# A change to a kernel

A Trainium2 kernel in raw Bass. Each change is traced through the code before it is run; then its result is given, and at the end why.

## The inputs

The reference program's inputs, by name, type and shape:

~~~text
x: float32 [12500, 32]
src: int32 [412500]
dst: int32 [412500]
edge_type_86: int32 [412500]
L0_gnn_attn_w: float32 [64]
L1_gnn_weight: float32 [16, 32, 32]
L1_gnn_w_comp: float32 [86, 16]
L1_gnn_self_loop_weight: float32 [32, 32]
L1_gnn_A1_w: float32 [32, 32]
L1_gnn_A1_b: float32 [32]
L1_gnn_A2_w: float32 [32, 32]
L1_gnn_A2_b: float32 [32]
L1_gnn_rel_emb: float32 [86, 32]
~~~

## The kernel

This version passes the check below. Parts that the changes do not touch are left out, as marked.

~~~python
from contextlib import ExitStack
import concourse.bass as bass
from concourse import mybir
fp32 = mybir.dt.float32
bf16 = mybir.dt.bfloat16
u32 = mybir.dt.uint32
ALU = mybir.AluOpType
ACT = mybir.ActivationFunctionType
AX = mybir.AxisListType
P = 128
N, D, E = 12500, 32, 412500
RELS, BASES = 86, 16
J = 98
NP = P * J
K = 62
GROUPS = 52
T = K * GROUPS
EP = P * T
EB = 512
NEB = EP // EB
SB = 14
SH = SB // 2
PAIRS = GROUPS // 2
F0 = D + 2
W0 = D + 3
RP = RELS // 2
HD = D // 2
W1 = D + 1 + HD
CN = 2 * D + RELS
JC = 2 * GROUPS
CHUNKS = 7
TB = 3
JQ = J // CHUNKS
WC = RELS * D + CN
PB = 512 // D
BIG = 1.0e38
FAR = 4.0e6
SLOPE = 0.01
EPS = 1e-5
assert E <= EP and T * (P - 1) < E and N <= NP and EP % EB == 0 and J % SB == 0
class Order:
    def __init__(self, engine, sem):
        self.engine, self.sem, self.base, self.count, self.per = engine, sem, 0, 0, None
    def done(self, ins):
        ins.then_inc(self.sem, 1)
        self.count += 1
        self.engine.wait_ge(self.sem, self.base + self.count)
    def enter(self, iteration, per):
        self.start, self.per = self.count, per
        self.base, self.count = self.start + iteration * per, 0
    def leave(self, iterations):
        assert self.count == self.per, (self.count, self.per)
        self.base, self.count = 0, self.start + iterations * self.per
def build(nc, x, src, dst, etype, attn_w, weight, w_comp, self_w, a1_w, a1_b, a2_w, a2_b, rel_emb, out):
    def dram(name, shape, dt=fp32):
        return nc.dram_tensor(name, shape, dt, kind="Internal").ap()
# ... lines 57 to 71 left out
    with ExitStack() as ctx:
        def sb(name, shape, dt=fp32):
            return ctx.enter_context(nc.sbuf_tensor(name, shape, dt))
        def sem(name):
            return ctx.enter_context(nc.semaphore(name))
        cont = sb("same_dst_as_before", [P, T])
        sdst_e = sb("dst_score_of_edge", [P, JC * D])
        curr = sdst_e[:, :].rearrange("p (j c) -> p j c", c=D)
# ... lines 80 to 95 left out
        wself = sb("self_loop_weights", [D, D])
        wattn = sb("attention_weights", [P, 2 * D])
        ident = sb("identity", [P, P])
# ... lines 99 to 111 left out
        idx = sb("edge_row_index", [P, 2, K], u32)
# ... lines 113 to 116 left out
        prev, cnt, full, thr, cbase, cedge, y0init, mnew, mcar, e1, e2, cneg = (one[:, i:i + 1] for i in range(12))
        ylast = sb("last_y_hat", [P, D])
        odd = sb("even_odd", [P, 2, 2 * K])
# ... lines 120 to 123 left out
        AW = 25800
        arena = sb("arena", [P, AW])
        def view(at, shape, dt=None):
            n = 1
            for s in shape:
# ... lines 129 to 139 left out
        place_at = [0]
        def take(shape, dt=None):
            v = view(place_at[0], shape, dt)
            n = 1
            for size in shape:
                n *= size
            place_at[0] += n
            return v
        srci, eti, dsti, dstf = (view(i * T, [T], dt) for i, dt in enumerate((u32, u32, u32, None)))
        samples = view(4 * T, [NEB])
        junk = sdst_e[:, 0:T]
        blocks = view(4 * T + NEB, [SB, EB])
        par = view(4 * T + NEB, [T, 2])
        rowi = eti
        z0 = view(0, [T])
        place_at[0] = 0
        g0 = view(4 * T + NEB + SB * EB, [2, K, F0])
        r0 = take([2, K, W0])
        b0 = take([K, D + 1])
        e0 = take([K])
        el0 = take([K])
        neg0 = take([K])
        tm0 = take([K])
        m0 = take([2, K + 1])
        d0 = take([2 * K])
        x0 = take([2 * K])
        ct = take([3 * P])
        cy = take([P])
        cn = take([P])
        cd = take([2 * P])
        cf = take([P])
        tb = view(0, [TB, RP * 2, W1])
        place_at[0] = TB * RELS * W1
        hsp = take([J + 1, P], bf16)
        hT = take([TB, P], bf16)
        xs = take([TB, D])
        xc = zeros[:, 0:JQ * D].rearrange("p (j c) -> p j c", c=D)
        sq = zeros[:, JQ * D:2 * JQ * D].rearrange("p (j c) -> p j c", c=D)
        place_at[0] = 0
        g1 = take([2, K, 2 * W1])
        z1 = take([2, K, D])
        m1 = take([K, 2, D])
        r1 = take([2, K, D])
        lg = take([K])
        th = take([K])
        av = take([K])
        aw = take([K, 2])
        pr = h[:, :, :].rearrange("p j c -> p (j c)")[:, 0:K * 2 * (HD + 1)].rearrange(
            "p (k a c) -> p k a c", a=2, c=HD + 1)
        ms = agg[:, :, :].rearrange("p j c -> p (j c)")[:, 0:K * D].rearrange("p (k c) -> p k c", c=D)
        cs = take([2, D])
        cT = take([2, P])
        ct1 = take([2 * P])
        cn1 = take([P])
        ps = ctx.enter_context(nc.psum_tensor("ps", [P, 8, 512], fp32))
        s_in = sem("s_in")
        s_x = sem("s_x")
        s_w = sem("s_w")
        s_pool_init = sem("s_pool_init")
        s_set = sem("s_set")
        s_v = sem("s_v")
        s_dstf = sem("s_dstf")
        s_dst_d = sem("s_dst_d")
        s_prev = sem("s_prev")
        s_last_d = sem("s_last_d")
# ... lines 205 to 222 left out
        s_zero1_d = sem("s_zero1_d")
        s_z0_d = sem("s_z0_d")
        s_z0 = sem("s_z0")
        s_y0init = sem("s_y0init")
        s_idx0 = [sem(f"s_idx0_{i}") for i in range(2)]
        s_g0 = [sem(f"s_g0_{i}") for i in range(2)]
        s_g0_free = sem("s_g0_free")
        s_d0 = sem("s_d0")
        s_x0 = sem("s_x0")
        s_r0 = sem("s_r0")
        s_r0_d = [sem(f"s_r0_d{i}") for i in range(2)]
        s_r0_free = sem("s_r0_free")
        s_cin = sem("s_cin")
        s_ct = sem("s_ct")
        s_cd = sem("s_cd")
        s_cx = sem("s_cx")
        s_cback = sem("s_cback")
        s_cb = sem("s_cb")
        s_crow = sem("s_crow")
# ... lines 242 to 263 left out
        s_yhat_d = sem("s_yhat_d")
        s_z1_d = sem("s_z1_d")
        s_yinit = sem("s_yinit")
        s_idx1 = [sem(f"s_idx1_{i}") for i in range(2)]
        s_g1 = [sem(f"s_g1_{i}") for i in range(2)]
        s_g1_free = sem("s_g1_free")
        s_z1 = [sem(f"s_z1_{i}") for i in range(2)]
        s_odd = [sem(f"s_odd{i}") for i in range(2)]
        s_lg = sem("s_lg")
        s_th = sem("s_th")
        s_r1 = sem("s_r1")
        s_r1_d = [sem(f"s_r1_d{i}") for i in range(2)]
        s_r1_free = sem("s_r1_free")
        s_cs = sem("s_cs")
        s_ctp = sem("s_ctp")
        s_cT = sem("s_cT")
        s_cmm = sem("s_cmm")
        s_curr = sem("s_curr")
        s_agg1 = [sem(f"s_agg1_{i}") for i in range(J // JQ)]
        s_out = sem("s_out")
        s_out_d = sem("s_out_d")
        SEG = -(-J // CHUNKS // TB) * TB
        SEGS = [SEG] * (CHUNKS - 1) + [J - SEG * (CHUNKS - 1)]
# ... lines 287 to 290 left out
        def edges(ap, lo, hi):
            return ap[lo * T:hi * T].rearrange("(p t) -> p t", t=T)
        def nodes(ap, lo, hi):
            return ap[lo * J:hi * J, :].rearrange("(p j) c -> p j c", j=J)
        def spread(ap, shape):
            return ap.unsqueeze(len(ap.shape)).to_broadcast(shape)
        block = ctx.enter_context(nc.Block())
        @block.sync
        def _(sp):
# ... lines 300 to 315 left out
            for b in range(2):
                sp.dma_start(idx[:, b, :], src_c[:, b * K:(b + 1) * K]).then_inc(s_idx0[b], 16)
            sp.wait_ge(s_feat0, 1)
            sp.dma_start(feat0_d.rearrange("(p j) c -> p j c", j=J), agg[:, :, 0:F0]).then_inc(s_feat0_d, 16)
# ... lines 320 to 325 left out
            sp.dma_start(prev[1:P, :], dst_chunks[0:P - 1, T - 1:T],
                         allow_slow_non_contiguous=True).then_inc(s_prev, 16)
            sp.dma_start(last_d.rearrange("(k c) -> k c", c=1),
                         dst_d.rearrange("(k e) c -> k (e c)", e=EB)[:, EB - 1:EB],
                         allow_slow_non_contiguous=True).then_inc(s_last_d, 16)
            sp.wait_ge(s_last_d, 16)
            sp.dma_start(samples, last_d.partition_broadcast(P)).then_inc(s_samples, 16)
# ... lines 333 to 339 left out
            sp.dma_start(a1b[:, D:D + 1], a1_b.rearrange("(a b) -> a b", b=1)).then_inc(s_w, 16)
            sp.dma_start(wself[:, :], self_w).then_inc(s_w, 16)
            for i, (w, bias) in enumerate(((a1_w, a1_b), (a2_w, a2_b))):
                at = RELS * D + i * D
# ... lines 344 to 364 left out
            sp.wait_ge(s_end_d, 32)
            sp.dma_start(start[:, :], end_d[0:NP].rearrange("(p j) -> p j", j=J)).then_inc(s_start, 16)
            row_c = row_d.rearrange("(p t) c -> p (t c)", t=T)
            sp.wait_ge(s_z0_d, 16 * J)
            sp.dma_start(z0, z0_d.rearrange("(p t) c -> p (t c)", t=T)).then_inc(s_z0, 16)
            z1_h = z1_d.rearrange("(p k t) c -> p k (t c)", p=P, t=K // 2)
            r0_c = r0_d.rearrange("(p t) c -> p t c", t=T)
            def store0(b, g, turn):
                sp.wait_ge(s_r0, g + 1)
                sp.dma_start(r0_c[:, bass.ds(g * K, K), :], r0[:, b, :, :]).then_inc(s_r0_d[b], 16)
                sp.wait_ge(s_r0_d[b], 16 * turn)
                sp.sem_inc(s_r0_free, 1)
                sp.dma_start(z1_h[:, bass.ds(g * 2, 2), :], zeros[:, :].unsqueeze(1).to_broadcast([P, 2, K * D // 2])) \
                    .then_inc(s_zero1_d, 16)
            with sp.Fori(0, PAIRS - 1) as it:
                for b in range(2):
                    store0(b, 2 * it + b, it + 1)
                    sp.dma_start(idx[:, b, :], src_c[:, bass.ds((2 * it + b + 2) * K, K)]).then_inc(s_idx0[b], 16)
            for b in range(2):
                store0(b, GROUPS - 2 + b, PAIRS)
            for b in range(2):
                sp.wait_ge(s_g0[b], 16 * K * PAIRS)
                sp.dma_start(idx[:, b, :], row_c[:, b * K:(b + 1) * K]).then_inc(s_idx1[b], 16)
            t_j = table_d.rearrange("(p j r) c -> p j (r c)", j=J, r=RP)
            def store_table(b, n):
                sp.wait_ge(s_ev_act, 6 * n + 12)
                sp.wait_ge(s_ev_dve, 4 * n + 8)
                sp.dma_start(t_j[:, bass.ds(n, 1), :].rearrange("p a c -> p (a c)"),
                             tb[:, b, :, :].rearrange("p r c -> p (r c)")).then_inc(s_tb[b], 16)
            store_table(0, 0)
# ... lines 395 to 408 left out
            def load1(b, at):
                sp.dma_start(z1[:, b, :, :], z1_c[:, bass.ds(at, K), :]).then_inc(s_z1[b], 16)
            def load_odd(b, at):
                sp.dma_start(odd[:, b, :], odd_c[:, bass.ds(at * 2, 2 * K)]).then_inc(s_odd[b], 16)
            def store1(b, g, turn):
                sp.wait_ge(s_r1, g + 1)
                sp.dma_start(r1_c[:, bass.ds(g * K, K), :], r1[:, b, :, :]).then_inc(s_r1_d[b], 16)
                sp.wait_ge(s_r1_d[b], 16 * turn)
                sp.sem_inc(s_r1_free, 1)
            for b in range(2):
                load1(b, b * K)
                load_odd(b, b * K)
            with sp.Fori(0, PAIRS - 1) as it:
                for b in range(2):
                    sp.wait_ge(s_g1[b], 16 * K * (it + 1))
                    sp.dma_start(idx[:, b, :], row_c[:, bass.ds((2 * it + b + 2) * K, K)]).then_inc(s_idx1[b], 16)
                    sp.wait_ge(s_lg, 2 * it + b + 1)
                    load1(b, (2 * it + b + 2) * K)
                    store1(b, 2 * it + b, it + 1)
                    load_odd(b, (2 * it + b + 2) * K)
            for b in range(2):
                store1(b, GROUPS - 2 + b, PAIRS)
            stores = 0
            for q in range(J // JQ):
                sp.wait_ge(s_out, q + 1)
                at = slice(q * JQ, (q + 1) * JQ)
# ... lines 435 to 443 left out
            sp.wait_ge(s_out_d, stores * 16)
            sp.wait_ge(s_zero1_d, 16 * GROUPS)
            sp.wait_ge(s_feat0_d, 16)
            sp.wait_ge(s_sdst_d, 16)
# ... lines 448 to 451 left out
        def _(pool):
            def gather(tile, table, index, done):
                pool.indirect_dma_start(tile, None, table, bass.IndirectOffsetOnAxis(ap=index, axis=0)) \
                    .then_inc(done, 16)
            pool.iota(nid_u[:, :], [[1, J]], base=0, channel_multiplier=J).then_inc(s_pool_init, 1)
            pool.iota(cbase_u[:, :], [[0, 1]], base=0, channel_multiplier=T).then_inc(s_pool_init, 1)
            pool.memset(ident[:, :], 0.0).then_inc(s_pool_init, 1)
            pool.wait_ge(s_pool_init, 3)
            pool.affine_select(out=ident[:, :], in_=ident[:, :], compare_op=ALU.not_equal, fill=1.0,
# ... lines 461 to 482 left out
            with pool.Fori(1, PAIRS) as it:
                for b in range(2):
# ... lines 485 to 487 left out
                    for k in range(K):
                        gather(g0[:, b, k, :], feat0_d, idx[:, b, k:k + 1], s_g0[b])
            def fix(rows, width, all_stored, turn):
                pool.wait_ge(all_stored, GROUPS + 2)
                gather(crow[:, 0:width], rows, cedge_u[:, 0:1], s_crow)
                pool.wait_ge(s_cfix, turn)
                pool.indirect_dma_start(rows, bass.IndirectOffsetOnAxis(ap=cedge_u[:, 0:1], axis=0),
                                        cfix[:, 0:width], None).then_inc(s_cfix_d, 16)
                pool.wait_ge(s_cfix_d, 16 * turn)
            fix(r0_d, W0, s_r0_free, 1)
            for j in range(J):
                gather(agg[:, j, :], r0_d, last[:, j:j + 1], s_agg0[j // JQ])
            pool.wait_ge(s_zero1_d, 16 * GROUPS)
            for j in range(J):
                if j == SEG * (CHUNKS - 2):
# ... lines 503 to 523 left out
        def _(act):
            act.wait_ge(s_sqrt_in, 1)
            act.activation(curr[:, 0:J, :], agg[:, :, 0:D], ACT.Square).then_inc(s_sq, 1)
            act.wait_ge(s_sqrt_in, 2)
            act.activation(rstd[:, :], small[:, :], ACT.Sqrt).then_inc(s_sqrt, 1)
            act.wait_ge(s_pool_init, 4)
            act.activation(identb[:, :], ident[:, :], ACT.Copy).then_inc(s_identb, 1)
            act.wait_ge(s_wps, 1)
            per = 5
            for q in range(0, D, per):
                n = min(per, D - q)
                act.activation(wall[0:D, 0:RELS * D].rearrange("i (r o) -> i o r", o=D)[:, q:q + n, :],
                               ps[0:D, q // per, 0:n * RELS].rearrange("i (o r) -> i o r", r=RELS),
                               ACT.Copy).then_inc(s_wrel, 1)
            act.activation(wall[:, RELS * D + 2 * D:WC], ps[0:D + 1, 7, 0:RELS], ACT.Copy).then_inc(s_wrel, 1)
            with act.Fori(0, GROUPS) as g:
                act.wait_ge(s_d0, g + 1)
                act.activation(x0, d0, ACT.Exp).then_inc(s_x0, 1)
            act.wait_ge(s_cd, 1)
            act.activation(cd[0:D + 1, :], cd[0:D + 1, :], ACT.Exp).then_inc(s_cx, 1)
            act.wait_ge(s_ce, 1)
            act.activation(one[:, 9:11], one[:, 9:11], ACT.Exp).then_inc(s_cex, 1)
            def root(c):
                at = slice(c * JQ, (c + 1) * JQ)
                act.wait_ge(s_sqrt_in, 3 + c)
                act.activation(rstd[:, at], small[:, at], ACT.Sqrt).then_inc(s_sqrt, 1)
            root(0)
            root(1)
            act.sem_inc(s_ev_act, 6)
            def take_transposed(b):
                act.activation(hT[:, b, :], ps[:, 7, 0:2 * P], ACT.Copy).then_inc(s_hT, 1)
            act.wait_ge(s_tp, 1)
            take_transposed(0)
            def slot(n, b):
                act.wait_ge(s_tp, n + 2)
                act.wait_ge(s_pnode, n + 1)
                take_transposed((b + 1) % TB)
                act.wait_ge(s_tb_free, n + 1)
                for q in (0, 2, 4):
                    act.wait_ge(s_pbank, 6 * n + q + 1)
                    act.activation(tb[:, b, q * PB:(q + 1) * PB, 0:D],
                                   ps[:, q, :].rearrange("p (r c) -> p r c", c=D),
                                   ACT.Copy).then_inc(s_ev_act, 1)
                act.wait_ge(s_pnode, n + 2)
                act.activation(xs[:, b, :], ps[:, 6, 0:D], ACT.Copy).then_inc(s_ev_act, 1)
                act.activation(tb[:, b, :, D], ps[:, 6, 2 * D:CN], ACT.Copy).then_inc(s_ev_act, 1)
                act.activation(yhat[:, bass.ds(n, 1), :].rearrange("p a c -> p (a c)"), ps[:, 6, D:2 * D],
                               ACT.Copy).then_inc(s_ev_act, 1)
            for c in range(CHUNKS):
                if 1 <= c < CHUNKS - 1:
                    root(c + 1)
                if c == CHUNKS - 2:
                    act.wait_ge(s_h1, CHUNKS)
                    act.dma_start(h1_d.rearrange("(p j) c -> p j c", j=J), h[:, :, :]).then_inc(s_h1_d, 16)
                with act.Fori(0, SEGS[c] // TB) as it:
                    for u in range(TB):
                        slot(SEG * c + TB * it + u, u)
                for u in range(SEGS[c] % TB):
                    slot(SEG * c + SEGS[c] // TB * TB + u, u)
            act.wait_ge(s_hl, 16 * J)
            with act.Fori(0, GROUPS) as g:
                act.wait_ge(s_lg, g + 1)
                act.activation(th, lg, ACT.Tanh, scale=float(D) ** -0.5).then_inc(s_th, 1)
                for i in range(2):
                    act.activation(cs[:, i, :], curr[:, bass.ds(2 * g + i, 1), :].rearrange("p a c -> p (a c)"),
                                   ACT.Copy).then_inc(s_cs, 1)
                act.wait_ge(s_ctp, g + 1)
                act.activation(cT[0:D, :, :].rearrange("c i p -> c (i p)"), ps[0:D, 4, 0:2 * P],
                               ACT.Copy).then_inc(s_cT, 1)
                act.wait_ge(s_cmm, g + 1)
                act.nop(nofuse=True)
                act.activation(curr[:, bass.ds(2 * g, 2), :].rearrange("p a c -> p (a c)"), ps[:, 5, 0:2 * D],
                               ACT.Copy).then_inc(s_curr, 1)
        @block.tensor
        def _(pe):
            pe.wait_ge(s_w, 160)
            bas = basis.rearrange("b (i o) -> b i o", o=D)
            for q in range(D):
                nc.tensor.matmul(ps[0:D, q // 5, q % 5 * RELS:(q % 5 + 1) * RELS], bas[:, :, q], comp_t[:, :],
                                 start=True, stop=True)
            nc.tensor.matmul(ps[0:D + 1, 7, 0:RELS], a1b[:, :], rel_t[:, :], start=True, stop=True) \
                .then_inc(s_wps, 1)
            pe.wait_ge(s_pool_init, 4)
            pe.wait_ge(s_wrel, 8)
            pe.wait_ge(s_cin, 1)
            for i in range(3):
                ins = nc.tensor.transpose(ps[0:D + 1, 0, i * P:(i + 1) * P], cin[:, i, :], ident[:, :])
            ins.then_inc(s_ct, 1)
            pe.wait_ge(s_cback, 1)
            nc.tensor.transpose(ps[:, 1, 0:D + 1], cn[0:D + 1, :], ident[0:D + 1, 0:D + 1])
            nc.tensor.transpose(ps[:, 1, D + 1:2 * D + 2], cy[0:D + 1, :], ident[0:D + 1, 0:D + 1]) \
                .then_inc(s_cb, 1)
            pe.wait_ge(s_h1, 1)
            pe.wait_ge(s_identb, 1)
            pe.wait_ge(s_wplaced, 9 * 16)
            def transpose_slot(n):
                parts = hsp[:, bass.ds(n, 1), :].rearrange("p a c -> p (a c)")
                for i in range(2):
                    ins = nc.tensor.matmul(ps[:, 7, i * P:(i + 1) * P], parts[:, i * P:(i + 1) * P], identb[:, :],
                                           start=True, stop=True)
                ins.then_inc(s_tp, 1)
            transpose_slot(0)
            pe.nop(nofuse=True).then_inc(s_pnode, 1)
            def slot(n, b):
                pe.wait_ge(s_hT, n + 1)
                pe.nop(nofuse=True)
                transpose_slot(n + 1)
                for q in range(6):
                    if q % 2 == 0:
                        pe.wait_ge(s_ev_act, 6 * n + q // 2 + 1)
                    else:
                        pe.wait_ge(s_ev_dve, 4 * n + q // 2 + 1)
                    cols = min(PB, RELS - q * PB) * D
                    at = slice(q * 512, q * 512 + cols)
                    nc.tensor.matmul(ps[:, q, 0:cols], hT[:, b, 0:P], wa[:, at], start=True, stop=False)
                    nc.tensor.matmul(ps[:, q, 0:cols], hT[:, b, P:2 * P], wb[:, at], start=False, stop=True) \
                        .then_inc(s_pbank, 1)
                pe.wait_ge(s_ev_act, 6 * n + 6)
                at = slice(RELS * D, WC)
                nc.tensor.matmul(ps[:, 6, 0:CN], hT[:, b, 0:P], wa[:, at], start=True, stop=False)
                nc.tensor.matmul(ps[:, 6, 0:CN], hT[:, b, P:2 * P], wb[:, at], start=False, stop=False)
                nc.tensor.matmul(ps[:, 6, 0:CN], ones3[:, :], wbias[:, :], start=False, stop=True) \
                    .then_inc(s_pnode, 1)
            for c in range(CHUNKS):
                pe.wait_ge(s_h1, min(c + 2, CHUNKS))
                with pe.Fori(0, SEGS[c] // TB) as it:
                    for u in range(TB):
                        slot(SEG * c + TB * it + u, u)
                for u in range(SEGS[c] % TB):
                    slot(SEG * c + SEGS[c] // TB * TB + u, u)
            with pe.Fori(0, GROUPS) as g:
                pe.wait_ge(s_cs, 2 * g + 2)
                for i in range(2):
                    ins = nc.tensor.transpose(ps[0:D, 4, i * P:(i + 1) * P], cs[:, i, :], ident[:, :])
                ins.then_inc(s_ctp, 1)
                pe.wait_ge(s_cT, g + 1)
                for i in range(2):
                    ins = nc.tensor.matmul(ps[:, 5, i * D:(i + 1) * D], cT[0:D, i, :], wself[:, :],
                                           start=True, stop=True)
                ins.then_inc(s_cmm, 1)
            pe.wait_ge(s_cin, 2)
            for i in range(2):
                ins = nc.tensor.transpose(ps[0:D, 0, i * P:(i + 1) * P], cin[:, i, 0:D], ident[:, :])
            ins.then_inc(s_ct, 1)
            pe.wait_ge(s_cback, 2)
            nc.tensor.transpose(ps[:, 1, 0:D], cn1[0:D, :], ident[0:D, 0:D]).then_inc(s_cb, 1)
        @block.vector
        def _(v):
            order = Order(v, s_v)
            done = order.done
            pad = e_rest
            v.memset(xt[:, :, :], 0.0)
# ... lines 676 to 686 left out
            roots = [0]
            def layer_norm(at, count, xc, sq, to, square=None):
                sm, wide = small[:, at], [P, count, D]
                done(v.tensor_reduce(sm, xt[:, at, :], AX.X, ALU.add))
# ... lines 691 to 694 left out
                else:
                    v.tensor_tensor(xc, xt[:, at, :], spread(sm, wide), ALU.add).then_inc(s_sqrt_in, 1)
                    v.wait_ge(square, 1)
                done(v.tensor_reduce(sm, sq, AX.X, ALU.add))
# ... lines 699 to 707 left out
            def weighted(half):
                w = wattn[:, half * D:(half + 1) * D].unsqueeze(1).to_broadcast([P, J, D])
                done(v.tensor_tensor(sq0, h0, w, ALU.mult))
# ... lines 711 to 749 left out
            for q in range(J // SH):
                v.wait_ge(s_blk[q % 2], 16 * SH * (q // 2 + 1))
                for i in range(SH):
                    j = q * SH + i
                    ins = v.tensor_scalar(junk[:, 0:EB], blocks[:, j % SB, :], nid[:, j:j + 1], None, ALU.is_le,
                                          ALU.add, accum_out=ccnt[:, j:j + 1])
                    if i < SH - 1:
                        done(ins)
                ins.then_inc(s_blk_used, 1)
                v.wait_ge(s_blk_used, q + 1)
            v.scalar_tensor_tensor(out=end[:, :], in0=kcnt[:, :], scalar=float(EB), in1=ccnt[:, :], op0=ALU.mult,
                                   op1=ALU.add).then_inc(s_end, 1)
            v.wait_ge(s_start, 16)
            done(v.tensor_tensor(nonempty[:, :], start[:, :], end[:, :], ALU.is_lt))
            done(v.tensor_scalar(kcnt[:, :], nonempty[:, :], -FAR, FAR, ALU.mult, ALU.add))
            v.tensor_tensor(scat[:, :], start[:, :], kcnt[:, :], ALU.add)
            v.tensor_scalar(last[:, :], end[:, :], -1.0, 0.0, ALU.add, ALU.max).then_inc(s_nodeidx, 1)
            v.wait_ge(s_z0, 16)
            v.wait_ge(s_y0init, 16)
            v.wait_ge(s_nodeidx, 1)
            done(v.tensor_tensor_scan(sdst_e[:, 0:T], cont[:, :], z0, y0init, ALU.mult, ALU.add))
            v.memset(m0[:, 1, K:K + 1], -BIG).then_inc(s_g0_free, 2)
            v.memset(r0[:, 1, K - 1:K, :], 0.0).then_inc(s_r0_free, 2)
            v.wait_ge(s_r0_free, 2)
            with v.Fori(0, PAIRS) as it:
                order.enter(it, 10)
                for b in range(2):
                    g = 2 * it + b
                    at = bass.ds(g * K, K)
                    v.wait_ge(s_g0[b], 16 * K * (it + 1))
                    v.tensor_scalar(neg0, cont[:, at], BIG, -BIG, ALU.mult, ALU.add)
                    done(v.tensor_tensor(e0, g0[:, b, :, D + 1], sdst_e[:, at], ALU.add))
                    done(v.scalar_tensor_tensor(out=el0, in0=e0, scalar=SLOPE, in1=e0, op0=ALU.mult, op1=ALU.max))
                    v.tensor_copy(m0[:, b, 0:1], m0[:, 1 - b, K:K + 1])
                    done(v.tensor_tensor_scan(m0[:, b, 1:K + 1], neg0, el0, m0[:, 1 - b, K:K + 1], ALU.add, ALU.max))
                    v.tensor_tensor(d0[:, K:2 * K], el0, m0[:, b, 1:K + 1], ALU.subtract)
                    done(v.tensor_tensor(tm0, m0[:, b, 0:K], neg0, ALU.add))
                    v.tensor_tensor(d0[:, 0:K], tm0, m0[:, b, 1:K + 1], ALU.subtract).then_inc(s_d0, 1)
                    v.wait_ge(s_x0, g + 1)
                    v.tensor_tensor(b0, g0[:, b, :, 0:D + 1], spread(x0[:, K:2 * K], [P, K, D + 1]), ALU.mult) \
                        .then_inc(s_g0_free, 1)
                    v.wait_ge(s_g0_free, g + 3)
                    v.wait_ge(s_r0_free, g + 1)
                    v.tensor_copy(r0[:, b, :, D + 2], idx[:, b, :])
                    done(v.tensor_copy(r0[:, b, :, D + 1], m0[:, b, 1:K + 1]))
                    for c in range(D + 1):
                        ins = v.tensor_tensor_scan(r0[:, b, :, c], x0[:, 0:K], b0[:, :, c],
                                                   r0[:, 1 - b, K - 1, c:c + 1], ALU.mult, ALU.add)
                    ins.then_inc(s_r0, 1)
                    v.wait_ge(s_r0, g + 1)
                order.leave(PAIRS)
            F, C = D + 1, P - 1
            tail = r0[:, 1, K - 1, :]
            v.tensor_copy(cin[:, 0, :], tail[:, 0:F])
            v.tensor_copy(cin[:, 1, :], tail[:, F:F + 1].to_broadcast([P, F]))
            v.tensor_scalar(cin[:, 2, :], thr.to_broadcast([P, F]), BIG, -BIG, ALU.mult, ALU.add).then_inc(s_cin, 1)
            v.tensor_scalar(cneg, cont[:, 0:1], BIG, -BIG, ALU.mult, ALU.add)
            v.memset(cd[0:F, :], 0.0)
            v.memset(cy[0:F, 0:1], -BIG)
            v.memset(cn[0:F, 0:1], 0.0)
            v.wait_ge(s_ct, 1)
            done(v.tensor_copy(ct[0:F, :], ps[0:F, 0, 0:3 * P]))
            sums, maxs, negs = (ct[0:F, i * P:i * P + C] for i in range(3))
            done(v.tensor_tensor_scan(cy[0:F, 1:P], negs, maxs, -BIG, ALU.add, ALU.max))
            done(v.tensor_tensor(cf[0:F, 0:C], cy[0:F, 0:C], negs, ALU.add))
            v.tensor_tensor(cd[0:F, 0:C], cf[0:F, 0:C], cy[0:F, 1:P], ALU.subtract)
# ... lines 816 to 834 left out
            v.memset(hsp[:, J, :], 0.0)
            v.wait_ge(s_zero1_d, 16 * GROUPS)
            def finish(q):
                at, wide = slice(q * JQ, (q + 1) * JQ), [P, JQ, D]
# ... lines 839 to 846 left out
                def place(first, count, part):
                    return v.tensor_copy(blocks8[:, :, first:first + count, :],
                                         part.unsqueeze(2).to_broadcast([P, JQ, count, D]))
# ... lines 850 to 859 left out
            def slot(n, b):
                v.wait_ge(s_tb_free, n + 1)
                for q in (1, 3, 5):
                    rels = min(PB, RELS - q * PB)
                    v.wait_ge(s_pbank, 6 * n + q + 1)
                    v.tensor_copy(tb[:, b, q * PB:q * PB + rels, 0:D],
                                  ps[:, q, 0:rels * D].rearrange("p (r c) -> p r c", c=D)).then_inc(s_ev_dve, 1)
                v.wait_ge(s_ev_act, 6 * n + 10)
                v.tensor_copy(tb[:, b, :, D + 1:W1].rearrange("p (r a) c -> p r a c", a=2),
                              xs[:, b, :].rearrange("p (a c) -> p a c", a=2).unsqueeze(1)
                              .to_broadcast([P, RP, 2, HD])).then_inc(s_ev_dve, 1)
            for c in range(CHUNKS):
                if 1 <= c < CHUNKS - 1:
                    finish(c + 1)
                with v.Fori(0, SEGS[c] // TB) as it:
                    for u in range(TB):
                        slot(SEG * c + TB * it + u, u)
                for u in range(SEGS[c] % TB):
                    slot(SEG * c + SEGS[c] // TB * TB + u, u)
            v.wait_ge(s_yinit, 16)
            v.memset(av, 0.0).then_inc(s_g1_free, 2)
            v.memset(r1[:, 1, K - 1:K, :], 0.0).then_inc(s_r1_free, 2)
            v.wait_ge(s_r1_free, 2)
            v.wait_ge(s_g1_free, 2)
            with v.Fori(0, PAIRS) as it:
                order.enter(it, 10)
                for b in range(2):
                    g = 2 * it + b
                    at = bass.ds(g * K, K)
                    v.wait_ge(s_z1[b], 16 * (it + 1))
                    for c in range(D):
                        ins = v.tensor_tensor_scan(z1[:, b, :, c], cont[:, at], z1[:, b, :, c], ylast[:, c:c + 1],
                                                   ALU.mult, ALU.add)
                    done(ins)
                    v.tensor_copy(ylast[:, :], z1[:, b, K - 1, :])
                    v.wait_ge(s_g1[b], 16 * K * (it + 1))
                    v.wait_ge(s_odd[b], 16 * (it + 1))
                    rows = g1[:, b, :, :].rearrange("p k (a c) -> p k a c", a=2)
                    which = odd[:, b, :].rearrange("p (k a) -> p k a", a=2)
                    v.tensor_tensor(pr[:, :, :, HD], rows[:, :, :, D], which, ALU.mult)
                    done(v.tensor_tensor(pr[:, :, :, 0:HD], rows[:, :, :, D + 1:W1],
                                         z1[:, b, :, :].rearrange("p k (a c) -> p k a c", a=2), ALU.mult))
                    v.tensor_reduce(lg, pr.rearrange("p k a c -> p k (a c)"), AX.X, ALU.add).then_inc(s_lg, 1)
                    v.wait_ge(s_th, g + 1)
                    done(v.tensor_scalar(av, th, 0.0, None, ALU.max))
                    done(v.tensor_tensor(aw, which, spread(av, [P, K, 2]), ALU.mult))
                    v.tensor_tensor(m1, rows[:, :, :, 0:D], spread(aw, [P, K, 2, D]), ALU.mult) \
                        .then_inc(s_g1_free, 1)
                    v.wait_ge(s_g1_free, g + 3)
                    done(v.tensor_tensor(ms, m1[:, :, 0, :], m1[:, :, 1, :], ALU.add))
                    v.wait_ge(s_r1_free, g + 1)
                    for c in range(D):
                        ins = v.tensor_tensor_scan(r1[:, b, :, c], cont[:, at], ms[:, :, c],
                                                   r1[:, 1 - b, K - 1, c:c + 1], ALU.mult, ALU.add)
                    ins.then_inc(s_r1, 1)
                    v.wait_ge(s_r1, g + 1)
                order.leave(PAIRS)
            v.tensor_copy(cin[:, 0, 0:D], r1[:, 1, K - 1, :])
            v.tensor_copy(cin[:, 1, 0:D], thr.to_broadcast([P, D])).then_inc(s_cin, 1)
            v.memset(cn1[0:D, 0:1], 0.0)
            v.wait_ge(s_ct, 2)
            done(v.tensor_copy(ct1[0:D, :], ps[0:D, 0, 0:2 * P]))
            v.tensor_tensor_scan(cn1[0:D, 1:P], ct1[0:D, P:P + C], ct1[0:D, 0:C], 0.0, ALU.mult, ALU.add) \
                .then_inc(s_cback, 1)
            v.wait_ge(s_cb, 2)
            done(v.tensor_copy(cnb[:, 0, 0:D], ps[:, 1, 0:D]))
            v.wait_ge(s_crow, 32)
            v.scalar_tensor_tensor(out=cfix[:, 0:D], in0=cnb[:, 0, 0:D], scalar=cont[:, 0:1], in1=crow[:, 0:D],
                                   op0=ALU.mult, op1=ALU.add).then_inc(s_cfix, 1)
            v.wait_ge(s_curr, GROUPS)
            for q in range(J // JQ):
                at = slice(q * JQ, (q + 1) * JQ)
# ... lines 932 to 934 left out
                v.scalar_tensor_tensor(out=xt[:, at, :], in0=yhat[:, at, :], scalar=0.0, in1=xt[:, at, :],
                                       op0=ALU.max, op1=ALU.add).then_inc(s_out, 1)
INPUTS = ["x", "src", "dst", "edge_type_86", "L0_gnn_attn_w", "L1_gnn_weight", "L1_gnn_w_comp",
          "L1_gnn_self_loop_weight", "L1_gnn_A1_w", "L1_gnn_A1_b", "L1_gnn_A2_w", "L1_gnn_A2_b", "L1_gnn_rel_emb"]
def kernel(**inputs):
# ... lines 940 to 944 left out
    for name in INPUTS:
        a = np.ascontiguousarray(inputs[name])
        arrays[f"in_{name}"] = a
        args.append(nc.dram_tensor(f"in_{name}", a.shape, mybir.dt.from_np(a.dtype), kind="ExternalInput").ap())
    args.append(nc.dram_tensor("out_0", (N, D), fp32, kind="ExternalOutput").ap())
# ... lines 950 to 953 left out
~~~

## The check

Each version is built for the chip and then run in the instruction-level simulator with its race detector on. The run must end, and the outputs must be finite and agree with the reference within bounds. A version can fail by a data race, a semaphore race, a deadlock, NaN or inf, wrong values, a read of memory that it has not written, or a refusal by the build. The simulator fills memory that was never written with NaN and refuses most reads of bytes that still belong to an earlier tile.

## Change 1, to the kernel above

~~~diff
--- before.py
+++ after.py
@@ -160,9 +160,7 @@
         el0 = take([K])
         neg0 = take([K])
         tm0 = take([K])
-        m0 = take([2, K + 1])
         d0 = take([2 * K])
-        x0 = take([2 * K])
         ct = take([3 * P])
         cy = take([P])
         cn = take([P])
@@ -178,12 +176,10 @@
         place_at[0] = 0
         g1 = take([2, K, 2 * W1])
         z1 = take([2, K, D])
-        m1 = take([K, 2, D])
+        m1e = take([K, D])
         r1 = take([2, K, D])
         lg = take([K])
-        th = take([K])
         av = take([K])
-        aw = take([K, 2])
         pr = h[:, :, :].rearrange("p j c -> p (j c)")[:, 0:K * 2 * (HD + 1)].rearrange(
             "p (k a c) -> p k a c", a=2, c=HD + 1)
         ms = agg[:, :, :].rearrange("p j c -> p (j c)")[:, 0:K * D].rearrange("p (k c) -> p k c", c=D)
@@ -192,6 +188,16 @@
         ct1 = take([2 * P])
         cn1 = take([P])
         ps = ctx.enter_context(nc.psum_tensor("ps", [P, 8, 512], fp32))
+        sdp = [ps[:, i, 0:K] for i in range(2)]
+        x0 = ps[:, 2, 0:2 * K]
+        neg0p, slope0 = (ps[:, 3, i * K:(i + 1) * K] for i in range(2))
+        m0 = ps[:, 3, 2 * K:4 * K + 2].rearrange("p (a k) -> p a k", a=2)
+        z1p = ps[:, 0:4, :].rearrange("p b (k c) -> p (b k) c", c=D)[:, 0:K, :]
+        m1o = z1p
+        contp = [ps[:, 4 + i, 0:K] for i in range(2)]
+        oddp = [ps[:, 4 + i, K:3 * K] for i in range(2)]
+        aw = ps[:, 6, 0:2 * K].rearrange("p (k a) -> p k a", a=2)
+        th = ps[:, 6, 2 * K:3 * K]
         s_in = sem("s_in")
         s_x = sem("s_x")
         s_w = sem("s_w")
@@ -229,6 +235,9 @@
         s_g0_free = sem("s_g0_free")
         s_d0 = sem("s_d0")
         s_x0 = sem("s_x0")
+        s_sde = sem("s_sde")
+        s_sdp = sem("s_sdp")
+        s_rx = sem("s_rx")
         s_r0 = sem("s_r0")
         s_r0_d = [sem(f"s_r0_d{i}") for i in range(2)]
         s_r0_free = sem("s_r0_free")
@@ -270,6 +279,8 @@
         s_z1 = [sem(f"s_z1_{i}") for i in range(2)]
         s_odd = [sem(f"s_odd{i}") for i in range(2)]
         s_lg = sem("s_lg")
+        s_contp = sem("s_contp")
+        s_z1_used = sem("s_z1_used")
         s_th = sem("s_th")
         s_r1 = sem("s_r1")
         s_r1_d = [sem(f"s_r1_d{i}") for i in range(2)]
@@ -371,6 +382,7 @@
             r0_c = r0_d.rearrange("(p t) c -> p t c", t=T)
             def store0(b, g, turn):
                 sp.wait_ge(s_r0, g + 1)
+                sp.wait_ge(s_rx, g + 1)
                 sp.dma_start(r0_c[:, bass.ds(g * K, K), :], r0[:, b, :, :]).then_inc(s_r0_d[b], 16)
                 sp.wait_ge(s_r0_d[b], 16 * turn)
                 sp.sem_inc(s_r0_free, 1)
@@ -422,7 +434,7 @@
                 for b in range(2):
                     sp.wait_ge(s_g1[b], 16 * K * (it + 1))
                     sp.dma_start(idx[:, b, :], row_c[:, bass.ds((2 * it + b + 2) * K, K)]).then_inc(s_idx1[b], 16)
-                    sp.wait_ge(s_lg, 2 * it + b + 1)
+                    sp.wait_ge(s_z1_used, 2 * it + b + 1)
                     load1(b, (2 * it + b + 2) * K)
                     store1(b, 2 * it + b, it + 1)
                     load_odd(b, (2 * it + b + 2) * K)
@@ -536,9 +548,21 @@
                                ps[0:D, q // per, 0:n * RELS].rearrange("i (o r) -> i o r", r=RELS),
                                ACT.Copy).then_inc(s_wrel, 1)
             act.activation(wall[:, RELS * D + 2 * D:WC], ps[0:D + 1, 7, 0:RELS], ACT.Copy).then_inc(s_wrel, 1)
-            with act.Fori(0, GROUPS) as g:
+            act.wait_ge(s_sde, 1)
+            act.activation(sdp[0], sdst_e[:, 0:K], ACT.Copy).then_inc(s_sdp, 1)
+            def soft0(g, b, more):
                 act.wait_ge(s_d0, g + 1)
                 act.activation(x0, d0, ACT.Exp).then_inc(s_x0, 1)
+                if more:
+                    act.activation(sdp[1 - b], sdst_e[:, bass.ds((g + 1) * K, K)], ACT.Copy).then_inc(s_sdp, 1)
+                act.wait_ge(s_r0_free, g + 1)
+                act.activation(r0[:, b, :, D + 2], idx[:, b, :], ACT.Copy)
+                act.activation(r0[:, b, :, D + 1], m0[:, b, 1:K + 1], ACT.Copy).then_inc(s_rx, 1)
+            with act.Fori(0, PAIRS - 1) as it:
+                for b in range(2):
+                    soft0(2 * it + b, b, True)
+            soft0(GROUPS - 2, 0, True)
+            soft0(GROUPS - 1, 1, False)
             act.wait_ge(s_cd, 1)
             act.activation(cd[0:D + 1, :], cd[0:D + 1, :], ACT.Exp).then_inc(s_cx, 1)
             act.wait_ge(s_ce, 1)
@@ -581,19 +605,31 @@
                 for u in range(SEGS[c] % TB):
                     slot(SEG * c + SEGS[c] // TB * TB + u, u)
             act.wait_ge(s_hl, 16 * J)
-            with act.Fori(0, GROUPS) as g:
+            def masks(b, g, turn):
+                act.wait_ge(s_odd[b], 16 * turn)
+                act.activation(contp[b], cont[:, bass.ds(g * K, K)], ACT.Copy)
+                act.activation(oddp[b], odd[:, b, :], ACT.Copy).then_inc(s_contp, 1)
+            def edges1(g, b, turn):
                 act.wait_ge(s_lg, g + 1)
                 act.activation(th, lg, ACT.Tanh, scale=float(D) ** -0.5).then_inc(s_th, 1)
+                if turn is not None:
+                    masks(1 - b, g + 1, turn)
                 for i in range(2):
                     act.activation(cs[:, i, :], curr[:, bass.ds(2 * g + i, 1), :].rearrange("p a c -> p (a c)"),
                                    ACT.Copy).then_inc(s_cs, 1)
                 act.wait_ge(s_ctp, g + 1)
-                act.activation(cT[0:D, :, :].rearrange("c i p -> c (i p)"), ps[0:D, 4, 0:2 * P],
+                act.activation(cT[0:D, :, :].rearrange("c i p -> c (i p)"), ps[0:D, 7, 0:2 * P],
                                ACT.Copy).then_inc(s_cT, 1)
                 act.wait_ge(s_cmm, g + 1)
                 act.nop(nofuse=True)
-                act.activation(curr[:, bass.ds(2 * g, 2), :].rearrange("p a c -> p (a c)"), ps[:, 5, 0:2 * D],
+                act.activation(curr[:, bass.ds(2 * g, 2), :].rearrange("p a c -> p (a c)"), ps[:, 7, 2 * P:2 * P + 2 * D],
                                ACT.Copy).then_inc(s_curr, 1)
+            masks(0, 0, 1)
+            with act.Fori(0, PAIRS - 1) as it:
+                edges1(2 * it, 0, it + 1)
+                edges1(2 * it + 1, 1, it + 2)
+            edges1(GROUPS - 2, 0, PAIRS)
+            edges1(GROUPS - 1, 1, None)
         @block.tensor
         def _(pe):
             pe.wait_ge(s_w, 160)
@@ -654,11 +690,11 @@
             with pe.Fori(0, GROUPS) as g:
                 pe.wait_ge(s_cs, 2 * g + 2)
                 for i in range(2):
-                    ins = nc.tensor.transpose(ps[0:D, 4, i * P:(i + 1) * P], cs[:, i, :], ident[:, :])
+                    ins = nc.tensor.transpose(ps[0:D, 7, i * P:(i + 1) * P], cs[:, i, :], ident[:, :])
                 ins.then_inc(s_ctp, 1)
                 pe.wait_ge(s_cT, g + 1)
                 for i in range(2):
-                    ins = nc.tensor.matmul(ps[:, 5, i * D:(i + 1) * D], cT[0:D, i, :], wself[:, :],
+                    ins = nc.tensor.matmul(ps[:, 7, 2 * P + i * D:2 * P + (i + 1) * D], cT[0:D, i, :], wself[:, :],
                                            start=True, stop=True)
                 ins.then_inc(s_cmm, 1)
             pe.wait_ge(s_cin, 2)
@@ -767,21 +803,25 @@
             v.wait_ge(s_z0, 16)
             v.wait_ge(s_y0init, 16)
             v.wait_ge(s_nodeidx, 1)
-            done(v.tensor_tensor_scan(sdst_e[:, 0:T], cont[:, :], z0, y0init, ALU.mult, ALU.add))
+            v.tensor_tensor_scan(sdst_e[:, 0:T], cont[:, :], z0, y0init, ALU.mult, ALU.add).then_inc(s_sde, 1)
+            v.wait_ge(s_sde, 1)
             v.memset(m0[:, 1, K:K + 1], -BIG).then_inc(s_g0_free, 2)
             v.memset(r0[:, 1, K - 1:K, :], 0.0).then_inc(s_r0_free, 2)
             v.wait_ge(s_r0_free, 2)
             with v.Fori(0, PAIRS) as it:
-                order.enter(it, 10)
+                order.enter(it, 12)
                 for b in range(2):
                     g = 2 * it + b
                     at = bass.ds(g * K, K)
+                    done(v.tensor_scalar(neg0p, cont[:, at], BIG, -BIG, ALU.mult, ALU.add))
+                    v.tensor_copy(neg0, neg0p)
+                    v.wait_ge(s_sdp, g + 1)
                     v.wait_ge(s_g0[b], 16 * K * (it + 1))
-                    v.tensor_scalar(neg0, cont[:, at], BIG, -BIG, ALU.mult, ALU.add)
-                    done(v.tensor_tensor(e0, g0[:, b, :, D + 1], sdst_e[:, at], ALU.add))
-                    done(v.scalar_tensor_tensor(out=el0, in0=e0, scalar=SLOPE, in1=e0, op0=ALU.mult, op1=ALU.max))
+                    done(v.tensor_tensor(e0, g0[:, b, :, D + 1], sdp[b], ALU.add))
+                    done(v.tensor_scalar(slope0, e0, SLOPE, None, ALU.mult))
+                    done(v.tensor_tensor(el0, slope0, e0, ALU.max))
                     v.tensor_copy(m0[:, b, 0:1], m0[:, 1 - b, K:K + 1])
-                    done(v.tensor_tensor_scan(m0[:, b, 1:K + 1], neg0, el0, m0[:, 1 - b, K:K + 1], ALU.add, ALU.max))
+                    done(v.tensor_tensor_scan(m0[:, b, 1:K + 1], neg0p, el0, m0[:, 1 - b, K:K + 1], ALU.add, ALU.max))
                     v.tensor_tensor(d0[:, K:2 * K], el0, m0[:, b, 1:K + 1], ALU.subtract)
                     done(v.tensor_tensor(tm0, m0[:, b, 0:K], neg0, ALU.add))
                     v.tensor_tensor(d0[:, 0:K], tm0, m0[:, b, 1:K + 1], ALU.subtract).then_inc(s_d0, 1)
@@ -790,13 +830,12 @@
                         .then_inc(s_g0_free, 1)
                     v.wait_ge(s_g0_free, g + 3)
                     v.wait_ge(s_r0_free, g + 1)
-                    v.tensor_copy(r0[:, b, :, D + 2], idx[:, b, :])
-                    done(v.tensor_copy(r0[:, b, :, D + 1], m0[:, b, 1:K + 1]))
                     for c in range(D + 1):
                         ins = v.tensor_tensor_scan(r0[:, b, :, c], x0[:, 0:K], b0[:, :, c],
                                                    r0[:, 1 - b, K - 1, c:c + 1], ALU.mult, ALU.add)
                     ins.then_inc(s_r0, 1)
                     v.wait_ge(s_r0, g + 1)
+                    v.wait_ge(s_rx, g + 1)
                 order.leave(PAIRS)
             F, C = D + 1, P - 1
             tail = r0[:, 1, K - 1, :]
@@ -882,34 +921,35 @@
             v.wait_ge(s_r1_free, 2)
             v.wait_ge(s_g1_free, 2)
             with v.Fori(0, PAIRS) as it:
-                order.enter(it, 10)
+                order.enter(it, 8)
                 for b in range(2):
                     g = 2 * it + b
-                    at = bass.ds(g * K, K)
+                    v.wait_ge(s_contp, g + 1)
                     v.wait_ge(s_z1[b], 16 * (it + 1))
                     for c in range(D):
-                        ins = v.tensor_tensor_scan(z1[:, b, :, c], cont[:, at], z1[:, b, :, c], ylast[:, c:c + 1],
+                        ins = v.tensor_tensor_scan(z1p[:, :, c], contp[b], z1[:, b, :, c], ylast[:, c:c + 1],
                                                    ALU.mult, ALU.add)
-                    done(ins)
-                    v.tensor_copy(ylast[:, :], z1[:, b, K - 1, :])
+                    ins.then_inc(s_z1_used, 1)
+                    v.wait_ge(s_z1_used, g + 1)
+                    v.tensor_copy(ylast[:, :], z1p[:, K - 1, :])
                     v.wait_ge(s_g1[b], 16 * K * (it + 1))
-                    v.wait_ge(s_odd[b], 16 * (it + 1))
                     rows = g1[:, b, :, :].rearrange("p k (a c) -> p k a c", a=2)
-                    which = odd[:, b, :].rearrange("p (k a) -> p k a", a=2)
+                    which = oddp[b].rearrange("p (k a) -> p k a", a=2)
                     v.tensor_tensor(pr[:, :, :, HD], rows[:, :, :, D], which, ALU.mult)
                     done(v.tensor_tensor(pr[:, :, :, 0:HD], rows[:, :, :, D + 1:W1],
-                                         z1[:, b, :, :].rearrange("p k (a c) -> p k a c", a=2), ALU.mult))
+                                         z1p.rearrange("p k (a c) -> p k a c", a=2), ALU.mult))
                     v.tensor_reduce(lg, pr.rearrange("p k a c -> p k (a c)"), AX.X, ALU.add).then_inc(s_lg, 1)
                     v.wait_ge(s_th, g + 1)
                     done(v.tensor_scalar(av, th, 0.0, None, ALU.max))
                     done(v.tensor_tensor(aw, which, spread(av, [P, K, 2]), ALU.mult))
-                    v.tensor_tensor(m1, rows[:, :, :, 0:D], spread(aw, [P, K, 2, D]), ALU.mult) \
+                    v.tensor_tensor(m1o, rows[:, :, 1, 0:D], spread(aw[:, :, 1], [P, K, D]), ALU.mult)
+                    v.tensor_tensor(m1e, rows[:, :, 0, 0:D], spread(aw[:, :, 0], [P, K, D]), ALU.mult) \
                         .then_inc(s_g1_free, 1)
                     v.wait_ge(s_g1_free, g + 3)
-                    done(v.tensor_tensor(ms, m1[:, :, 0, :], m1[:, :, 1, :], ALU.add))
+                    done(v.tensor_tensor(ms, m1e, m1o, ALU.add))
                     v.wait_ge(s_r1_free, g + 1)
                     for c in range(D):
-                        ins = v.tensor_tensor_scan(r1[:, b, :, c], cont[:, at], ms[:, :, c],
+                        ins = v.tensor_tensor_scan(r1[:, b, :, c], contp[b], ms[:, :, c],
                                                    r1[:, 1 - b, K - 1, c:c + 1], ALU.mult, ALU.add)
                     ins.then_inc(s_r1, 1)
                     v.wait_ge(s_r1, g + 1)
~~~

### Trace

**Step 1. The hunks in order.**
- Arena, layer 0: `m0` and `x0` leave, so `d0`, `ct`, `cy`, `cn`, `cd`, `cf` slide down.
- Arena, layer 1: `m1` becomes `m1e` (1984 words); `th` and `aw` leave; `r1`, `lg`, `av`, `cs`, `cT`, `ct1`, `cn1` slide down.
- PSUM names: `sdp` banks 0/1; `x0` bank 2; `neg0p`, `slope0`, `m0` bank 3; `z1p`/`m1o` banks 0-3; `contp`/`oddp` banks 4/5; `aw`/`th` bank 6.
- New semaphores: `s_sde`, `s_sdp`, `s_rx`, `s_contp`, `s_z1_used`.
- SP: `store0` also waits `s_rx`; `load1` is gated by `s_z1_used`.
- ACT: `soft0` adds the sdp copies and two r0 columns; `masks` and `edges1` are new.
- PE: group transposes and matmuls move to bank 7.
- DVE: layer 0 has 12 dones per pair, layer 1 has 8; operands are renamed.

**Step 2. Arena.** r0 4340, b0 2046 and four K-vectors 248 put `d0` at 6634..6758, and `cf` ends at 7782, far below g0. `z0` (0..3224) lies under r0, but r0's memset follows `v.wait_ge(s_sde, 1)`. Layer 1: g1 ends at 12152, z1 at 16120, m1e at 18104, r1 at 22072, cn1 at 22900. All but g1 reach into hsp (12642..25314), whose last PE read precedes the last `s_pbank` that DVE waits on. The shift adds no new neighbour.

**Step 3. PSUM shapes.** `m0` takes columns 124..250 of bank 3, 126 words for 2x63. `z1p` has 16 rows of 32 per bank, 64 rows cut to 62. oddp columns 62..186, th 124..186 and aw 0..124 all fit without overlap. Everything is fp32, a 4-byte dtype, as the PSUM write rule demands.

**Step 4. Do any DVE instructions take two PSUM tensors?** The Trainium skill's PSUM page says a second one reads as zeros, and exempts pointer scalars. Layer 0: e0 has g0 (SBUF) and sdp; el0 has slope0 and e0 (SBUF); the m0 scan has neg0p and el0, with m0 only as a scalar; tm0 uses m0 with `neg0`, which is the SBUF copy; b0 has g0 and x0; the r0 scans have x0 and b0. Layer 1: the z1 scan has contp and z1; pr has rows and oddp, then rows and z1p; aw has which and `av` (SBUF); m1o and m1e have rows and aw; ms has `m1e` (SBUF) and m1o; the r1 scan has contp and ms. Each has one, and splitting m1 into m1e/m1o is what keeps ms legal.

**Step 5. Layer 0 trips.** g=0: ACT writes sdp[0] after `s_sde` 1, then `s_sdp`=1. DVE writes neg0p, waits `s_sdp` 1, and computes to `s_d0`=1. ACT writes x0 (bank 2), then sdp[1] (bank 1). DVE meanwhile reads bank 2 only. ACT next reads m0[:,0] in bank 3; is DVE in bank 3 then? Its r0 scans read x0, and `v.wait_ge(s_rx, g + 1)` holds the next neg0p. g=25 (b=1): ACT writes sdp[0], last read at g=24, before `s_d0`. g=51: `more` is False, and `s_sdp` has reached 52, the value waited for.

**Step 6. r0 and idx.** ACT writes columns D+1 and D+2 and DVE writes 0..D, which are disjoint bytes. ACT waits `s_r0_free` g+1: 2 from the memset plus g-1 stores, so store g-2 is finished. idx[b] is reloaded after `store0`, which now waits `s_rx`. Its load is known to ACT through the gathers and `s_d0`. The first `s_idx1` loads also come after both final stores in SP order. Dones per b: neg0p, e0, slope0, el0, scan, tm0, so 12 per pair agrees.

**Step 7. First use of bank 3.** `v.memset(m0[:, 1, K:K + 1], -BIG)` and neg0p run before any wait on `s_sdp`. PE filled bank 3 with weight products and ACT evacuated them (`s_wrel`). What orders DVE after that? `s_sde` is DVE's own. The printed `s_z0` wait hangs on SP's program order. PE needs `s_wplaced` 144 before its slots, and no printed line issues those nine DMAs. They must carry weights made from `wall`, which needs `s_wrel`. ACT is printed whole and lacks them, and SP between the start load and `store_table(0, 0)` lacks them. SP's hidden lines 344-364 are a natural place and precede the z0 load; pool's hidden 461-482 is the other. The ordering is probable but not shown in print.

**Step 8. Hand-over after layer 0.** PE transposes into bank 0 after `s_cin`, which DVE issues after `s_rx` 52. The last sdp[0] write (g=49) was consumed at g=50. The table phase reuses banks 0-5 after `s_h1`, later still in DVE order.

**Step 9. Layer 1 entry.** DVE writes banks 0-3, and ACT evacuated banks 0 and 2. DVE first waits `s_contp` 1, which ACT raises after its slots. Bank 4 was ACT's own evacuation. Bank 5 was DVE's, and ACT writes it only after `s_lg` 1. Could the earlier dependence on `s_hl` hang? Before the change DVE already needed `s_th` behind `s_hl` in group 0, and the added dependency covers only the z1 scan and products before `s_lg`. Nothing printed makes the hl gathers need those.

**Step 10. Layer 1 trips.** g=0: DVE reads bank 4, fills z1p, sets `s_z1_used`=1 and `s_lg`=1. ACT writes th (bank 6) while DVE waits `s_th`, then masks(1, 1, 1) writes bank 5 while DVE uses 4, 6 and 0-3. g=1: masks(0, 2, 2) waits `s_odd[0]` 32; SP issues that load after `s_r1` 1, already met. It overwrites bank 4, last read in group 0's r1 scan, before `s_lg` 2. g=49: masks(0, 50, 26) needs 416, one first load plus 25. g=50: masks(1, 51, 26) likewise. g=51 has None. No cycle appears.

**Step 11. Reuse in a group.** m1o overwrites z1p after `done(pr)`, and ylast was copied earlier in the queue. ms reads m1o after `s_g1_free`, whose increment sits on the later m1e. The next z1 scan follows ms's done. z1[b] is free once the last scan completes, because pr now reads z1p. odd[b] is reloaded after `s_r1`, which implies `s_contp`. Dones: pr, av, aw, ms give 8 per pair.

**Step 12. Bank 7.** The transposes fill columns 0..256 and the matmuls 256..320. ACT reads the first after `s_ctp`, and PE's matmul waits `s_cT`. ACT reads the second after `s_cmm`. PE's next transposes wait for both `cs` copies, which follow that read in ACT's strict FIFO. Nothing accumulates, so cleared bits do no harm, and no DVE access to bank 7 is printed here.

**Step 13. Weighing.** No certain fault was met. The riskiest new access is DVE's memset of m0 in bank 3, with its ordering against the weight evacuation resting on the hidden lines before the z0 load. Among printed lines, ACT's bank 3 read of m0 is closed by `v.wait_ge(s_rx, g + 1)`. The forecast is a pass, with a bank conflict at m0's first write as the main alternative.

Verdict before the run: it passes the check (chance of passing: 77 in 100).

### Result

The version passed the check. It also gave the right result on a Trainium2 chip.

## Why change 1 passed

A near version failed with a data race:

~~~text
PsumBankConflict: PSUM bank conflict (core 0): DVE WRITE(ps) and the earlier Activation WRITE(ps) both use PSUM bank 0, partitions 0-31, and nothing orders them: the earlier instruction is Activation instruction #12 and engine DVE is only synchronized with Activation instructions through #11.
Prior Instruction I-3512 : ACT Activation wait:S[s_sde]>=1 out=[dt.float32@ps_set:[[4096, 128], [1, 62]]] in=[dt.float32@dst_score_of_edge_set:[[3328, 128], [1, 62]], 0, 1, 0] func=ActivationFunctionType.Copy  update:S[s_sdp]++1
Current Instruction I-6411 : DVE Memset out=[dt.float32@ps_set+497:[[4096, 128], [1, 1]]] mode=Const constant=4271273625  update:S[s_g0_free]+=2
~~~

From that version to this one (the hunks that bear on the fault; 6 others are left out):

~~~diff
--- before.py
+++ after.py
@@ -189,14 +189,14 @@
         cn1 = take([P])
         ps = ctx.enter_context(nc.psum_tensor("ps", [P, 8, 512], fp32))
-        sdp = [ps[:, 0, i * K:(i + 1) * K] for i in range(2)]
-        x0 = ps[:, 0, 2 * K:4 * K]
-        neg0p, slope0 = (ps[:, 0, i * K:(i + 1) * K] for i in range(4, 6))
-        m0 = ps[:, 0, 6 * K:8 * K + 2].rearrange("p (a k) -> p a k", a=2)
+        sdp = [ps[:, i, 0:K] for i in range(2)]
+        x0 = ps[:, 2, 0:2 * K]
+        neg0p, slope0 = (ps[:, 3, i * K:(i + 1) * K] for i in range(2))
+        m0 = ps[:, 3, 2 * K:4 * K + 2].rearrange("p (a k) -> p a k", a=2)
         z1p = ps[:, 0:4, :].rearrange("p b (k c) -> p (b k) c", c=D)[:, 0:K, :]
         m1o = z1p
-        contp = [ps[:, 4, i * K:(i + 1) * K] for i in range(2)]
-        oddp = [ps[:, 4, (2 + 2 * i) * K:(4 + 2 * i) * K] for i in range(2)]
-        aw = ps[:, 4, 6 * K:8 * K].rearrange("p (k a) -> p k a", a=2)
-        th = ps[:, 5, 256:256 + K]
+        contp = [ps[:, 4 + i, 0:K] for i in range(2)]
+        oddp = [ps[:, 4 + i, K:3 * K] for i in range(2)]
+        aw = ps[:, 6, 0:2 * K].rearrange("p (k a) -> p k a", a=2)
+        th = ps[:, 6, 2 * K:3 * K]
         s_in = sem("s_in")
         s_x = sem("s_x")
~~~

The easiest place to break is the start of the layer 0 edge loop. `s_sde` releases two engines at once. ACT runs `act.activation(sdp[0], sdst_e[:, 0:K], ACT.Copy)`, while DVE goes on to `v.memset(m0[:, 1, K:K + 1], -BIG)` and then `neg0p`. DVE waits on `s_sdp` only later, so nothing orders the two writes.

The lines that keep this right are the placements: `sdp = [ps[:, i, 0:K] for i in range(2)]` uses banks 0 and 1, `x0` bank 2, and `neg0p`, `slope0` and `m0` bank 3.

The near version had `sdp`, `x0`, `neg0p`, `slope0` and `m0` all in bank 0. Its message names this very pair: I-3512, the Copy that waits `S[s_sde]>=1`, and I-6411, the memset at `ps_set+497`. That offset is 6*62 + 63 + 62 = 497, the old `m0[:, 1, K]`. Their columns were disjoint. The deciding rule, from the message and the PSUM skill page, is that two engines may not use one bank and quadrant at once, whatever the address.

The same separation lets ACT write the next `sdp` while DVE reads `x0`.

The trace in hindsight. The forecast was right. Step 1 set out the banks that decide the case, but no step paired the first `sdp[0]` copy with the `m0` memset. Step 7 noticed that the memset runs "before any wait on `s_sdp`", then examined only the older weight evacuation of bank 3. Step 13 therefore named the right write with another partner.

The message settles step 7's doubt: DVE is synchronized "through #11". ACT's printed instructions before the `sdp[0]` copy are Square, Sqrt, the `identb` copy and eight `s_wrel` copies, 11 in all, so the evacuation is ordered. Step 7 rested on left-out lines and a guess about where the `s_wplaced` DMAs stand. Step 9's view of the `s_hl` gathers rested on left-out lines too; the pass shows no hang.

To carry over. When scratch operands of two engines move into PSUM, list for each semaphore that releases both engines what each touches before their next mutual wait, the loop's initial memsets included, and check that these accesses fall in different banks, not merely different columns.
